# A change to a kernel

A Trainium2 kernel in Tile for eight cores. Each change is traced through the code before it is run; then its result is given, and at the end why.

## The inputs

From the reference program:

~~~python
kernel_name = 'mk_macaron_d1_jaxref_r8_f296b4'
~~~

The reference program's inputs, by name, type and shape, before any split over the cores:

~~~text
L0_attn_x: bfloat16 [4, 512, 128]
L0_attn_wq: bfloat16 [128, 16, 64]
L0_attn_bq: bfloat16 [16, 64]
L0_attn_wk: bfloat16 [128, 16, 64]
L0_attn_bk: bfloat16 [16, 64]
L0_attn_wv: bfloat16 [128, 16, 64]
L0_attn_bv: bfloat16 [16, 64]
L0_attn_wo: bfloat16 [16, 64, 128]
L0_attn_bo: bfloat16 [128]
L0_ffn_gate_w: bfloat16 [128, 8]
L0_ffn_gate_b: bfloat16 [8]
L0_ffn_w1: bfloat16 [8, 128, 512]
L0_ffn_b1: bfloat16 [8, 512]
L0_ffn_w2: bfloat16 [8, 512, 128]
L0_ffn_b2: bfloat16 [8, 128]
L0_ffn_ln_g: bfloat16 [128]
L0_ffn_ln_b: bfloat16 [128]
~~~

## The kernel

This version passes the check below.

~~~python
import concourse.bass as bass
from concourse import mybir
from concourse.libnrt import get_dma_mask_from_physical, logical_to_physical_core_id
AF = mybir.ActivationFunctionType
OP = mybir.AluOpType
BF = mybir.dt.bfloat16
F32 = mybir.dt.float32
ET = mybir.EngineType
EPS_LN = 1e-5
EPS_Z = 1e-6
TEMP = 0.9
NE = 8
def input_shard_spec():
    return {"L0_attn_x": ("core_a", ("core_b", "hbm"), None), "L0_attn_wo": (("core_b", "hbm"), None, None)}
def _route(arm, rank):
    lg = arm.logical
    node = arm.node_id_4
    me = logical_to_physical_core_id(lg, node, trn_type="TRN2")
    dst = logical_to_physical_core_id(lg - lg % 8 + rank, node, trn_type="TRN2")
    mask = get_dma_mask_from_physical(me, dst)
    return dict(pid=dst % 8, routing_id=arm.pa.rid, dma_engine_mask=mask), bin(mask).count("1")
def kernel(tc, ins, outs):
    nc = tc.nc
    V, S, G, T = nc.vector, nc.scalar, nc.gpsimd, nc.tensor
    out = outs[0]
    ins = {k: v[tuple(slice(None) for _ in v.shape)] for k, v in ins.items()}
    nosync = mybir.DependencyInfo(mybir.DependencyClass.NoSync, mybir.DependencyReason.DATA)
    def behind(i, after):
        tc.add_manual_dep(i.ins, after.ins.name, nosync, reason="issue order")
    with (
        tc.sbuf_pool(name="const", bufs=1) as cp,
        tc.sbuf_pool(name="work", bufs=4) as wp,
        tc.sbuf_pool(name="small", bufs=6) as sp,
        tc.psum_pool(name="big", bufs=4) as pbig,
        tc.psum_pool(name="py", bufs=2) as py,
        tc.psum_pool(name="pf", bufs=1) as pf,
        tc.psum_pool(name="pm", bufs=1) as pm,
    ):
        def row_bc(ap, n, p=128):
            return ap.rearrange("(o d) -> o d", o=1).to_broadcast([p, n])
        def ctile(shape, dt, name):
            return cp.tile(shape, dt, name=name)
        x0 = ctile([128, 2, 128], BF, "x0")
        w1s = ctile([128, NE, 512], BF, "w1s")
        w1 = ctile([128, NE, 512], BF, "w1")
        w2 = ctile([128, NE, 4, 128], BF, "w2")
        gwb = ctile([128, 8], BF, "gwb")
        g0b = ctile([128, 8], BF, "g0b")
        b2sb = ctile([8, 128], BF, "b2sb")
        lng_b = ctile([128, 128], BF, "lng_b")
        lnb_b = ctile([128, 128], BF, "lnb_b")
        bo_b = ctile([128, 128], BF, "bo_b")
        bq_r = ctile([64, 128], BF, "bq_r")
        mone = ctile([128, 1], F32, "mone")
        bkv = ctile([128, 512], BF, "bkv")
        wk = ctile([128, 1024], BF, "wk")
        wv = ctile([128, 1024], BF, "wv")
        wq = ctile([128, 1024], BF, "wq")
        wo = ctile([128, 2, 128], BF, "wo")
        wtile = ctile([128, 512], BF, "wtile")
        idf = ctile([128, 128], F32, "idf")
        idb = ctile([128, 128], BF, "idb")
        mt = ctile([128, 128], BF, "mt")
        mhalf = ctile([128, 1], F32, "mhalf")
        xn = ctile([128, 4, 128], F32, "xn")
        ones = ctile([128, 128], BF, "ones")
        dum = ctile([128, 1], F32, "dum")
        gw = ctile([128, 8], F32, "gw")
        gp = ctile([128, 128], F32, "gp")
        lnb_h = ctile([128, 128], F32, "lnb_h")
        ind = ctile([64, 4, 128], BF, "ind")
        selz = ctile([16, 8, 2, 64], BF, "selz")
        ksb = ctile([128, 2, 8, 16], BF, "ksb")
        kvp = ctile([128, 2, 4, 136], BF, "kvp")
        kvr = ctile([128, 2, 4, 136], BF, "kvr")
        kv2 = ctile([128, 2, 2, 128], F32, "kv2")
        kvs = ctile([128, 2, 128], BF, "kvs")
        w2s = ctile([128, 2, 2, 128], BF, "w2s")
        gath = ctile([128, 2, 8, 128], BF, "gath")
        x1 = ctile([128, 2, 128], F32, "x1")
        x2 = ctile([128, 2, 128], F32, "x2")
        x1b = ctile([128, 2, 128], F32, "x1b")
        xo = ctile([128, 2, 128], BF, "xo")
        xaT = ctile([128, 2, 128], BF, "xaT")
        km = ctile([128, 2, 1024], BF, "km")
        vv = ctile([128, 2, 1024], BF, "vv")
        qm = ctile([128, 2, 8, 128], BF, "qm")
        qz = ctile([128, 2, 8, 128], BF, "qz")
        W2 = ctile([128, 2, 8, 128], BF, "W2")
        late = [G.memset(bkv[:], 1.0), G.memset(bq_r[:], 1.0)]
        P = nc.sync
        def ld_w1(e):
            P.dma_start(out=w1s[:, e:e + 2], in_=ins["L0_ffn_w1"][e:e + 2].rearrange("e d f -> d e f"))
        def ld_w2(e):
            P.dma_start(out=w2[:, e:e + 2], in_=ins["L0_ffn_w2"][e:e + 2].rearrange("e (p j) d -> p e j d", j=4))
        P.dma_start(out=x0[:], in_=ins["L0_attn_x"].rearrange("b p d -> p b d"))
        ld_w1(0)
        P.dma_start(out=w1[127:128], in_=ins["L0_ffn_b1"].rearrange("(o e) f -> o e f", o=1))
        ld_w1(2)
        ld_w2(0)
        ld_w1(4)
        ld_w2(2)
        ld_w1(6)
        ld_w2(4)
        P.dma_start(out=b2sb[:], in_=ins["L0_ffn_b2"])
        ld_w2(6)
        P.dma_start(out=lng_b[:], in_=row_bc(ins["L0_ffn_ln_g"], 128))
        P.dma_start(out=lnb_b[:], in_=row_bc(ins["L0_ffn_ln_b"], 128))
        P.dma_start(out=wk[:], in_=ins["L0_attn_wk"].rearrange("f h d -> f (h d)"))
        P.dma_start(out=bkv[0:33:32], in_=ins["L0_attn_bk"].rearrange("(a h) d -> a (h d)", a=2))
        P.dma_start(out=bkv[64:97:32], in_=ins["L0_attn_bv"].rearrange("(a h) d -> a (h d)", a=2))
        P.dma_start(out=wv[:], in_=ins["L0_attn_wv"].rearrange("f h d -> f (h d)"))
        P.dma_start(out=bo_b[:], in_=row_bc(ins["L0_attn_bo"], 128))
        P.dma_start(out=wq[:], in_=ins["L0_attn_wq"].rearrange("f h d -> f (h d)"))
        bq_f = ins["L0_attn_bq"].rearrange("(c t) d -> c (t d)", t=2)
        P.dma_start(out=bq_r[0:4, :], in_=bq_f[0:4])
        P.dma_start(out=bq_r[32:36, :], in_=bq_f[4:8])
        P.dma_start(out=wo[:], in_=ins["L0_attn_wo"].rearrange("(c t) m f -> (t m) c f", t=2))
        class Blk:
            pass
        last_pow = [None]
        def rstd(mv):
            ve = sp.tile([128, 1], F32, name="ve")
            V.tensor_scalar(ve[:], mv[:, 1:2], EPS_LN, None, op0=OP.add)
            r = sp.tile([128, 1], F32, name="rstd")
            last_pow[0] = G.tensor_tensor(r[:], ve[:], mhalf[:], op=OP.pow)
            return r
        def stats(xap):
            st = sp.tile([128, 6], F32, name="st")
            V.bn_stats(st[:], xap)
            mv = sp.tile([128, 2], F32, name="mv")
            V.bn_aggr(mv[:], st[:])
            return mv, rstd(mv)
        def prep(e, act):
            ps = pbig.tile([128, 512], F32, name="big")
            T.matmul(ps[:], mt[:], w1s[:, e, :], start=True, stop=True)
            if act:
                S.copy(w1[0:127, e], ps[0:127])
            else:
                V.tensor_copy(w1[0:127, e], ps[0:127])
        def normed(k, i, xb, mv, r):
            V.tensor_scalar(xn[:, i, 0:127], xb[:, 0:127], mv[:, 0:1], r[:], op0=OP.subtract, op1=OP.mult)
            k.tp = pm.tile([128, 128], F32, name="m")
            T.transpose(k.tp[:], xn[:, i], idf[:])
            k.xT = wp.tile([128, 128], BF, name="xT")
            V.tensor_copy(k.xT[:], k.tp[:])
            k.xTf = wp.tile([128, 128], F32, name="xTf")
            S.copy(k.xTf[:], k.tp[:])
        def gates(k):
            lg = pm.tile([128, 8], F32, name="m")
            T.matmul(lg[:], k.xTf[:], gw[:], start=True, stop=True)
            yield
            u = sp.tile([128, 8], F32, name="u")
            V.tensor_copy(u[:], lg[:])
            yield
            mx = sp.tile([128, 8], F32, name="mx")
            V.max(mx[:], u[:])
            yield
            a = sp.tile([128, 8], F32, name="a")
            V.scalar_tensor_tensor(a[:], u[:], mx[:, 0:1], u[:], op0=OP.subtract, op1=OP.add)
            yield
            w = sp.tile([128, 8], F32, name="w")
            V.tensor_scalar(w[:], a[:], mx[:, 1:2], None, op0=OP.subtract)
            th = sp.tile([128, 8], F32, name="th")
            S.activation(th[:], w[:], AF.Tanh, scale=0.5 / TEMP)
            yield
            kh = sp.tile([128, 8], F32, name="kh")
            V.tensor_scalar(kh[:], u[:], mx[:, 1:2], 0.5, op0=OP.is_ge, op1=OP.mult)
            yield
            k.p = sp.tile([128, 8], F32, name="p")
            V.scalar_tensor_tensor(k.p[:], th[:], 1.0, kh[:], op0=OP.add, op1=OP.mult)
            k.acc = wp.tile([128, 128], F32, name="acc")
            yield
        def up(k, e):
            k.h = getattr(k, "h", {})
            hps = pbig.tile([128, 4, 128], F32, name="big")
            for j in range(4):
                T.matmul(hps[:, j], w1[:, e, :].rearrange("d (p j) -> d j p", j=4)[:, j, :], k.xT[:], start=True, stop=True, skip_group_check=True)
            k.h[e] = wp.tile([128, 4, 128], BF, name="hT")
            return S.activation(k.h[e][:], hps[:], AF.Gelu)
        def down(k, e, first):
            y = py.tile([128, 128], F32, name="y")
            for j in range(4):
                T.matmul(y[:], k.h[e][:, j], w2[:, e, j], start=(j == 0), stop=(j == 3))
            if first:
                V.tensor_scalar(k.acc[:], y[:], k.p[:, e:e + 1], None, op0=OP.mult)
            else:
                V.scalar_tensor_tensor(k.acc[:], y[:], k.p[:, e:e + 1], k.acc[:], op0=OP.mult, op1=OP.add)
        def pT(k):
            ptp = pm.tile([8, 128], F32, name="m")
            T.transpose(ptp[:], k.p[:], idf[:])
            k.pT = sp.tile([8, 128], BF, name="pT")
            V.tensor_copy(k.pT[:], ptp[:])
        def bias2(k):
            yb = py.tile([128, 128], F32, name="y")
            T.matmul(yb[:], k.pT[:], b2sb[:], start=True, stop=True)
            V.tensor_tensor(k.acc[:], yb[:], k.acc[:], op=OP.add)
        def finish(k, xres, dst):
            xb2 = wp.tile([128, 128], F32, name="xb2")
            G.tensor_tensor(xb2[:], xres, lnb_h[:], op=OP.add)
            mv, r = stats(k.acc[:])
            t = wp.tile([128, 128], F32, name="t")
            V.scalar_tensor_tensor(t[:], k.acc[:], mv[:, 0:1], gp[:], op0=OP.subtract, op1=OP.mult)
            yield
            V.scalar_tensor_tensor(dst, t[:], r[:], xb2[:], op0=OP.mult, op1=OP.add)
        def ln2(b):
            mv, r = stats(x1[:, b])
            G.tensor_tensor(x1b[:, b], x1[:, b], bo_b[:], op=OP.add)
            yield
            xnb = wp.tile([128, 128], BF, name="xnb")
            V.tensor_scalar(xnb[:], x1[:, b], mv[:, 0:1], r[:], op0=OP.subtract, op1=OP.mult)
            yield
            tp = pm.tile([128, 128], BF, name="m")
            T.transpose(tp[:], xnb[:], idb[:])
            V.tensor_copy(xaT[:, b], tp[:])
            yield
        def chain1(k, b):
            yield from finish(k, x0[:, b], x1[:, b])
            yield from ln2(b)
        def exps(ps):
            e = wp.tile([128, 512], BF, name="e")
            S.activation(e[:], ps, AF.Exp, bias=mone[:])
            return e
        def phi(dst, ps, e):
            V.scalar_tensor_tensor(dst, e[:], 1.0, ps, op0=OP.min, op1=OP.max)
        def kvmm(b, gs):
            pss = []
            for g in gs:
                ps = pbig.tile([128, 512], F32, name="big")
                pss.append(ps)
                n = 2 if g < 2 else 1
                T.matmul(ps[:], ones[32 * g:32 * g + n, :], bkv[32 * g:32 * g + n, :], start=True, stop=False, tile_position=(32 * g, 0), skip_group_check=True)
            for i, g in enumerate(gs):
                h = slice((g % 2) * 512, (g % 2) * 512 + 512)
                T.matmul(pss[i][:], xaT[:, b], (wk, wv)[g // 2][:, h], start=False, stop=True, skip_group_check=True)
            return pss
        def qmm(b):
            pss = []
            for h in range(2):
                ps = pbig.tile([128, 4, 128], F32, name="big")
                pss.append(ps)
                T.matmul(ps[:], bq_r[32 * h:32 * h + 5, :], ind[32 * h:32 * h + 5], start=True, stop=False, tile_position=(32 * h, 0), skip_group_check=True)
            for h in range(2):
                for c in range(4 * h, 4 * h + 4):
                    T.matmul(pss[h][:, c % 4], wq[:, c * 128:(c + 1) * 128], xaT[:, b], start=False, stop=True, skip_group_check=True)
            return [ps[:].rearrange("p c t -> p (c t)") for ps in pss]
        def qdst(b, h):
            return qm[:, b, 4 * h:4 * h + 4].rearrange("p c t -> p (c t)")
        def half(h):
            return slice(512 * h, 512 * h + 512)
        def kvacc(b):
            kvps = [py.tile([128, 4, 128], F32, name="y") for h in range(2)]
            for c in range(8):
                s = slice(c * 128, (c + 1) * 128)
                T.matmul(kvps[c // 4][:, c % 4], vv[:, b, s], km[:, b, s], start=True, stop=True, skip_group_check=True)
            ksp = pm.tile([128, 8], F32, name="m")
            for c in range(8):
                T.matmul(ksp[:, c:c + 1], km[:, b, c * 128:(c + 1) * 128], ones[:, 0:1], start=True, stop=True, skip_group_check=True)
            for h in range(2):
                V.tensor_copy(kvp[0:64, b, 2 * h:2 * h + 2, 0:128].rearrange("p q (c d) -> p q c d", c=2), kvps[h][0:64, :, 0:64].rearrange("p (q c) d -> p q c d", q=2))
                S.copy(kvp[64:128, b, 2 * h:2 * h + 2, 0:128].rearrange("p q (c d) -> p q c d", c=2), kvps[h][64:128, :, 64:128].rearrange("p (q c) d -> p q c d", q=2))
            V.tensor_copy(kvp[:, b, :, 128:136], ksp[:].unsqueeze(1).to_broadcast([128, 4, 8]))
        def kvsend(cc, b):
            for arm in tc.SwitchCoreId([ET.Pool], n=256):
                rank = arm.logical % 8
                tot = 0
                for d in (1, 2, 3, 0):
                    q = (rank + d) % 4
                    rt, n = _route(arm, rank // 4 * 4 + q)
                    tot += n
                    cc.remote_dma(kvr[:, b, rank % 4], kvp[:, b, q], remote_sem=cc.sems[b], **rt)
                cc.wait_inc(cc.sems[b], tot, acquire=[kvr[:, b]])
        def ksums(b):
            for t in range(2):
                r = slice(64 * t, 64 * t + 64)
                with nc.allow_low_precision("bf16 matmul operand"):
                    V.tensor_reduce(ksb[r, b].rearrange("p c h -> p (c h)")[:, t:127 + t:18], kvr[r, b, :, 128:136].rearrange("p s c -> p c s"), axis=mybir.AxisListType.X, op=OP.add)
        def kvsum(b):
            V.tensor_tensor(kv2[:, b], kvr[:, b, 0:2, 0:128], kvr[:, b, 2:4, 0:128], op=OP.add)
            V.tensor_tensor(kvs[:, b], kv2[:, b, 0], kv2[:, b, 1], op=OP.add)
        def w2mm(b):
            w2p = pm.tile([128, 2, 128], F32, name="m")
            for c in range(2):
                for t in range(2):
                    r = slice(64 * t, 64 * t + 64)
                    T.matmul(w2p[r, c], kvs[r, b, 64 * c:64 * c + 64], wo[r, c], start=True, stop=True, tile_position=(64 * t, 64 * t), skip_group_check=True)
            S.copy(w2s[:, b], w2p[:])
        def w2send(cc, b):
            for arm in tc.SwitchCoreId([ET.Pool], n=256):
                rank = arm.logical % 8
                tot = 0
                for d in (1, 2, 3, 0):
                    rt, n = _route(arm, rank // 4 * 4 + (rank + d) % 4)
                    tot += n
                    cc.remote_dma(W2[:, b, 2 * (rank % 4):2 * (rank % 4) + 2], w2s[:, b], remote_sem=cc.sems[4 + b], **rt)
                cc.wait_inc(cc.sems[4 + b], tot, acquire=[W2[:, b]])
        def zfac(b):
            den = pm.tile([128, 16], F32, name="m")
            for c in range(8):
                T.matmul(den[:], qm[:, b, c], ksb[:, b, c], start=(c == 0), stop=(c == 7))
            yield
            de = sp.tile([128, 16], F32, name="de")
            V.tensor_scalar(de[:], den[:], EPS_Z, None, op0=OP.add)
            z = sp.tile([128, 16], F32, name="z")
            V.reciprocal(z[:], de[:])
            zp = pm.tile([16, 128], F32, name="m")
            T.transpose(zp[:], z[:], idf[:])
            yield
            zT = sp.tile([16, 128], BF, name="zT")
            V.tensor_copy(zT[:], zp[:])
            zrs = []
            for h in range(2):
                zr = pbig.tile([128, 4, 128], F32, name="big")
                for c in range(4 * h, 4 * h + 4):
                    T.matmul(zr[:, c % 4], selz[:, c].rearrange("p t d -> p (t d)"), zT[:], start=True, stop=True, skip_group_check=True)
                zrs.append(zr)
            yield
            for h in range(2):
                V.tensor_tensor(qz[:, b, 4 * h:4 * h + 4], qm[:, b, 4 * h:4 * h + 4], zrs[h][:], op=OP.mult)
                yield
        def attn_out(b):
            at = py.tile([128, 128], F32, name="y")
            for c in range(8):
                T.matmul(at[:], qz[:, b, c], W2[:, b, c], start=(c == 0), stop=(c == 7))
            V.tensor_tensor(x2[:, b], at[:], x1b[:, b], op=OP.add)
        def run(g):
            for _ in g:
                pass
        def fill(n):
            ps = pf.tile([128, 512], F32, name="f")
            for _ in range(n):
                T.matmul(ps[:], wtile[:, 0:128], wtile[:], start=True, stop=True, skip_group_check=True)
        def step(g, n=1):
            for _ in range(n):
                next(g, None)
        with tc.manual_schedule(engines={ET.DVE, ET.Activation, ET.PE}):
            V.memset(idf[:], 0.0)
            i0 = G.affine_select(out=idf[:], in_=idf[:], pattern=[[-1, 128]], compare_op=OP.not_equal, fill=1.0, base=0, channel_multiplier=1)
            V.memset(wtile[:], 0.0)
            V.memset(dum[:], 0.0)
            S.activation(dum[:], dum[:], AF.Gelu)
            V.memset(mhalf[:], -0.5)
            V.memset(xn[:, :, 127:128], 1.0)
            V.memset(ones[:], 1.0)
            V.memset(g0b[:], 0.0)
            V.memset(mone[:], -1.0)
            V.tensor_copy(idb[:], idf[:])
            i1 = G.affine_select(out=mt[:], in_=idb[:], pattern=[[0, 128]], compare_op=OP.not_equal, fill=-1.0, base=-127, channel_multiplier=1)
            behind(G.dma_start(out=gwb[0:127], in_=ins["L0_ffn_gate_w"][0:127, :]), i0)
            behind(G.dma_start(out=g0b[0:127], in_=ins["L0_ffn_gate_w"][127:128, :].to_broadcast([127, 8])), i0)
            behind(G.dma_start(out=gwb[127:128], in_=ins["L0_ffn_gate_b"].rearrange("(o e) -> o e", o=1)), i0)
            V.memset(gath[:], 0.0)
            with tc.collective(replica_groups=[list(range(8))], shared_outs=[kvr[:], W2[:], gath[:]], sems=6) as cc:
                fill(9)
                kA, kB = Blk(), Blk()
                mA, rA = stats(x0[:, 0])
                mB, rB = stats(x0[:, 1])
                for m in late:
                    behind(m, last_pow[0])
                behind(G.memset(selz[:], 1.0), last_pow[0])
                G.affine_select(out=selz[:], in_=selz[:], pattern=[[-2, 8], [-1, 2], [0, 64]], compare_op=OP.is_equal, fill=0.0, base=0, channel_multiplier=1)
                behind(G.memset(ksb[:], 0.0), last_pow[0])
                behind(G.memset(ind[:], 1.0), last_pow[0])
                for g in (0, 32):
                    G.affine_select(out=ind[g:g + 4], in_=ind[g:g + 4], pattern=[[-1, 4], [0, 128]], compare_op=OP.is_equal, fill=0.0, base=0, channel_multiplier=1)
                prep(0, True)
                prep(1, True)
                normed(kA, 0, x0[:, 0], mA, rA)
                normed(kB, 1, x0[:, 1], mB, rB)
                V.tensor_tensor(gw[:], gwb[:], g0b[:], op=OP.subtract)
                gA, gB = gates(kA), gates(kB)
                chA, chB = chain1(kA, 0), chain1(kB, 1)
                seq = [(kA, 0), (kA, 1), (kB, 0), (kA, 2), (kB, 1)] + [(kA, e) for e in range(3, 8)] + [(kB, e) for e in range(2, 8)]
                def ffn(seq, hooks):
                    done = set()
                    LA = 2
                    for i in range(len(seq) + LA):
                        if i < len(seq):
                            up(*seq[i])
                        for f in hooks.get(i, ()):
                            f()
                        if i >= LA:
                            k, e = seq[i - LA]
                            down(k, e, id(k) not in done)
                            done.add(id(k))
                def consts():
                    V.tensor_scalar(gp[:], lng_b[:], 0.5, None, op0=OP.mult)
                    V.tensor_scalar(lnb_h[:], lnb_b[:], 0.5, None, op0=OP.mult)
                hooks = {}
                def hook(i, *fs):
                    hooks.setdefault(i, []).extend(fs)
                hook(0, lambda: prep(2, False), lambda: step(gA), lambda: step(gB))
                hook(1, lambda: prep(3, True), lambda: [step(g) for _ in range(6) for g in (gA, gB)])
                hook(2, lambda: prep(4, False))
                hook(3, lambda: prep(5, True))
                hook(4, lambda: prep(6, False))
                hook(6, lambda: prep(7, False))
                hook(7, lambda: consts())
                hook(8, lambda: pT(kA), lambda: pT(kB))
                hook(10, lambda: bias2(kA))
                hook(12, lambda: step(chA))
                hook(13, lambda: bias2(kB))
                hook(14, lambda: step(chA))
                hook(16, lambda: step(chA))
                hook(17, lambda: step(chA))
                ffn(seq, hooks)
                ka = kvmm(0, (0, 1))
                va = kvmm(0, (2, 3))
                eka = [exps(ka[h][:]) for h in range(2)]
                for h in range(2):
                    S.copy(vv[:, 0, half(h)], va[h][:])
                step(chB)
                phi(km[:, 0, half(0)], ka[0][:], eka[0])
                step(chB)
                phi(km[:, 0, half(1)], ka[1][:], eka[1])
                fill(6)
                kvacc(0)
                kvsend(cc, 0)
                step(chB)
                fill(1)
                qa = qmm(0)
                eqa = [exps(qa[h]) for h in range(2)]
                step(chB)
                kb = kvmm(1, (0, 1))
                ekb = [exps(kb[h][:]) for h in range(2)]
                fill(2)
                phi(qdst(0, 0), qa[0], eqa[0])
                phi(qdst(0, 1), qa[1], eqa[1])
                vb = kvmm(1, (2, 3))
                ksums(0)
                kvsum(0)
                zA = zfac(0)
                step(zA)
                w2mm(0)
                w2send(cc, 0)
                for h in range(2):
                    S.copy(vv[:, 1, half(h)], vb[h][:])
                fill(2)
                step(zA)
                phi(km[:, 1, half(0)], kb[0][:], ekb[0])
                fill(1)
                step(zA)
                phi(km[:, 1, half(1)], kb[1][:], ekb[1])
                step(zA, 2)
                fill(2)
                kvacc(1)
                kvsend(cc, 1)
                fill(2)
                attn_out(0)
                kA, kB = Blk(), Blk()
                mA, rA = stats(x2[:, 0])
                qb = qmm(1)
                eqb = [exps(qb[h]) for h in range(2)]
                phi(qdst(1, 0), qb[0], eqb[0])
                fill(5)
                normed(kA, 2, x2[:, 0], mA, rA)
                phi(qdst(1, 1), qb[1], eqb[1])
                gA = gates(kA)
                zB = zfac(1)
                fA, fB = finish(kA, x2[:, 0], xo[:, 0]), finish(kB, x2[:, 1], xo[:, 1])
                def store(b):
                    for arm in tc.SwitchCoreId([ET.Pool], n=256):
                        rank = arm.logical % 8
                        rt, n = _route(arm, 0)
                        cc.remote_dma(gath[:, b, rank], xo[:, b], remote_sem=cc.sems[2 + b], **rt)
                        if b == 1 and rank == 0:
                            tot = 0
                            me = logical_to_physical_core_id(arm.logical, arm.node_id_4, trn_type="TRN2")
                            for s in range(8):
                                src = logical_to_physical_core_id(arm.logical + s, arm.node_id_4, trn_type="TRN2")
                                tot += bin(get_dma_mask_from_physical(src, me)).count("1")
                            for i in range(2):
                                cc.wait_inc(cc.sems[2 + i], tot, acquire=[gath[:, i]])
                hooks = {}
                def frontB():
                    kB.mv, kB.r = stats(x2[:, 1])
                hook(1, lambda: run(gA), lambda: ksums(1), lambda: kvsum(1))
                hook(2, lambda: w2mm(1), lambda: w2send(cc, 1), lambda: step(zB))
                hook(3, lambda: step(zB, 2), lambda: pT(kA))
                hook(4, lambda: step(zB, 2), lambda: bias2(kA))
                hook(5, lambda: attn_out(1))
                hook(5, lambda: frontB())
                hook(7, lambda: normed(kB, 3, x2[:, 1], kB.mv, kB.r))
                hook(8, lambda: run(gB2()))
                hook(11, lambda: step(fA))
                hook(13, lambda: step(fA), lambda: store(0), lambda: pT(kB))
                hook(14, lambda: bias2(kB))
                def gB2():
                    return gates(kB)
                seq = [(kA, e) for e in range(8)] + [(kB, e) for e in range(8)]
                ffn(seq, hooks)
                run(fB)
                store(1)
        o = out.rearrange("b (q p) d -> b p q d", q=4)
        for b in range(2):
            for a in range(2):
                (nc.sync, nc.scalar)[a].dma_start(out=o[2 * a + b], in_=gath[:, b, 4 * a:4 * a + 4])
~~~

## The check

Each version is built for the chip and then run in the instruction-level simulator with its race detector on. The run must end, and the outputs must be finite and agree with the reference within bounds. A version can fail by a data race, a semaphore race, a deadlock, NaN or inf, wrong values, a read of memory that it has not written, or a refusal by the build. The simulator fills memory that was never written with NaN and refuses most reads of bytes that still belong to an earlier tile. Tile gives a tile its slot at its first write; tiles of one tag take their slots in the order in which the code first writes them, while other ready work may be reordered; a deadlock over slots is found when the kernel is built.

## Change 1, to the kernel above

~~~diff
--- before.py
+++ after.py
@@ -171,6 +171,34 @@
             V.scalar_tensor_tensor(k.p[:], th[:], 1.0, kh[:], op0=OP.add, op1=OP.mult)
             k.acc = wp.tile([128, 128], F32, name="acc")
             yield
+        def gates2(ka, kb):
+            bc = lambda ap: ap.to_broadcast([128, 2, 8])
+            lg = pm.tile([128, 2, 8], F32, name="m")
+            for i, k in enumerate((ka, kb)):
+                T.matmul(lg[:, i], k.xTf[:], gw[:], start=True, stop=True, skip_group_check=True)
+            u = sp.tile([128, 2, 8], F32, name="u2")
+            V.tensor_copy(u[:], lg[:])
+            yield
+            mx = sp.tile([128, 2, 8], F32, name="mx2")
+            for i in range(2):
+                V.max(mx[:, i], u[:, i])
+            t2 = sp.tile([128, 2, 8], F32, name="t2")
+            V.tensor_tensor(t2[:], u[:], bc(mx[:, :, 1:2]), op=OP.subtract)
+            t1 = sp.tile([128, 2, 8], F32, name="t1")
+            V.tensor_tensor(t1[:], u[:], bc(mx[:, :, 0:1]), op=OP.subtract)
+            w = sp.tile([128, 2, 8], F32, name="w2")
+            V.tensor_tensor(w[:], t1[:], t2[:], op=OP.add)
+            th = sp.tile([128, 2, 8], F32, name="th2")
+            S.activation(th[:], w[:], AF.Tanh, scale=0.5 / TEMP)
+            kh = sp.tile([128, 2, 8], F32, name="kh2")
+            V.tensor_scalar(kh[:], t2[:], 0.0, 0.5, op0=OP.is_ge, op1=OP.mult)
+            yield
+            p = sp.tile([128, 2, 8], F32, name="p2")
+            V.scalar_tensor_tensor(p[:], th[:], 1.0, kh[:], op0=OP.add, op1=OP.mult)
+            for i, k in enumerate((ka, kb)):
+                k.p = p[:, i]
+                k.acc = wp.tile([128, 128], F32, name="acc")
+            yield
         def up(k, e):
             k.h = getattr(k, "h", {})
             hps = pbig.tile([128, 4, 128], F32, name="big")
@@ -198,20 +226,34 @@
         def finish(k, xres, dst):
             xb2 = wp.tile([128, 128], F32, name="xb2")
             G.tensor_tensor(xb2[:], xres, lnb_h[:], op=OP.add)
-            mv, r = stats(k.acc[:])
+            st = sp.tile([128, 6], F32, name="st")
+            V.bn_stats(st[:], k.acc[:])
+            yield
+            mv = sp.tile([128, 2], F32, name="mv")
+            V.bn_aggr(mv[:], st[:])
+            yield
+            r = rstd(mv)
             t = wp.tile([128, 128], F32, name="t")
             V.scalar_tensor_tensor(t[:], k.acc[:], mv[:, 0:1], gp[:], op0=OP.subtract, op1=OP.mult)
             yield
             V.scalar_tensor_tensor(dst, t[:], r[:], xb2[:], op0=OP.mult, op1=OP.add)
+            yield
         def ln2(b):
-            mv, r = stats(x1[:, b])
+            st = sp.tile([128, 6], F32, name="st")
+            V.bn_stats(st[:], x1[:, b])
             G.tensor_tensor(x1b[:, b], x1[:, b], bo_b[:], op=OP.add)
+            yield
+            mv = sp.tile([128, 2], F32, name="mv")
+            V.bn_aggr(mv[:], st[:])
+            yield
+            r = rstd(mv)
             yield
             xnb = wp.tile([128, 128], BF, name="xnb")
             V.tensor_scalar(xnb[:], x1[:, b], mv[:, 0:1], r[:], op0=OP.subtract, op1=OP.mult)
             yield
             tp = pm.tile([128, 128], BF, name="m")
             T.transpose(tp[:], xnb[:], idb[:])
+            yield
             V.tensor_copy(xaT[:, b], tp[:])
             yield
         def chain1(k, b):
@@ -223,23 +265,26 @@
             return e
         def phi(dst, ps, e):
             V.scalar_tensor_tensor(dst, e[:], 1.0, ps, op0=OP.min, op1=OP.max)
-        def kvmm(b, gs):
+        def kvbias(gs):
             pss = []
             for g in gs:
                 ps = pbig.tile([128, 512], F32, name="big")
                 pss.append(ps)
                 n = 2 if g < 2 else 1
                 T.matmul(ps[:], ones[32 * g:32 * g + n, :], bkv[32 * g:32 * g + n, :], start=True, stop=False, tile_position=(32 * g, 0), skip_group_check=True)
-            for i, g in enumerate(gs):
+            return pss
+        def kvmain(b, gs, pss):
+            for ps, g in zip(pss, gs):
                 h = slice((g % 2) * 512, (g % 2) * 512 + 512)
-                T.matmul(pss[i][:], xaT[:, b], (wk, wv)[g // 2][:, h], start=False, stop=True, skip_group_check=True)
-            return pss
-        def qmm(b):
+                T.matmul(ps[:], xaT[:, b], (wk, wv)[g // 2][:, h], start=False, stop=True, skip_group_check=True)
+        def qbias():
             pss = []
             for h in range(2):
                 ps = pbig.tile([128, 4, 128], F32, name="big")
                 pss.append(ps)
                 T.matmul(ps[:], bq_r[32 * h:32 * h + 5, :], ind[32 * h:32 * h + 5], start=True, stop=False, tile_position=(32 * h, 0), skip_group_check=True)
+            return pss
+        def qmain(b, pss):
             for h in range(2):
                 for c in range(4 * h, 4 * h + 4):
                     T.matmul(pss[h][:, c % 4], wq[:, c * 128:(c + 1) * 128], xaT[:, b], start=False, stop=True, skip_group_check=True)
@@ -257,8 +302,9 @@
             for c in range(8):
                 T.matmul(ksp[:, c:c + 1], km[:, b, c * 128:(c + 1) * 128], ones[:, 0:1], start=True, stop=True, skip_group_check=True)
             for h in range(2):
-                V.tensor_copy(kvp[0:64, b, 2 * h:2 * h + 2, 0:128].rearrange("p q (c d) -> p q c d", c=2), kvps[h][0:64, :, 0:64].rearrange("p (q c) d -> p q c d", q=2))
-                S.copy(kvp[64:128, b, 2 * h:2 * h + 2, 0:128].rearrange("p q (c d) -> p q c d", c=2), kvps[h][64:128, :, 64:128].rearrange("p (q c) d -> p q c d", q=2))
+                for t in range(2):
+                    r = slice(64 * t, 64 * t + 64)
+                    S.copy(kvp[r, b, 2 * h:2 * h + 2, 0:128].rearrange("p q (c d) -> p q c d", c=2), kvps[h][r, :, 64 * t:64 * t + 64].rearrange("p (q c) d -> p q c d", q=2))
             V.tensor_copy(kvp[:, b, :, 128:136], ksp[:].unsqueeze(1).to_broadcast([128, 4, 8]))
         def kvsend(cc, b):
             for arm in tc.SwitchCoreId([ET.Pool], n=256):
@@ -295,7 +341,7 @@
                     cc.remote_dma(W2[:, b, 2 * (rank % 4):2 * (rank % 4) + 2], w2s[:, b], remote_sem=cc.sems[4 + b], **rt)
                 cc.wait_inc(cc.sems[4 + b], tot, acquire=[W2[:, b]])
         def zfac(b):
-            den = pm.tile([128, 16], F32, name="m")
+            den = pf.tile([128, 16], F32, name="f") if b else pm.tile([128, 16], F32, name="m")
             for c in range(8):
                 T.matmul(den[:], qm[:, b, c], ksb[:, b, c], start=(c == 0), stop=(c == 7))
             yield
@@ -303,21 +349,26 @@
             V.tensor_scalar(de[:], den[:], EPS_Z, None, op0=OP.add)
             z = sp.tile([128, 16], F32, name="z")
             V.reciprocal(z[:], de[:])
-            zp = pm.tile([16, 128], F32, name="m")
+            zp = pf.tile([16, 128], F32, name="f") if b else pm.tile([16, 128], F32, name="m")
             T.transpose(zp[:], z[:], idf[:])
             yield
             zT = sp.tile([16, 128], BF, name="zT")
             V.tensor_copy(zT[:], zp[:])
             zrs = []
             for h in range(2):
-                zr = pbig.tile([128, 4, 128], F32, name="big")
+                if b == 1 and h == 1:
+                    yield
+                zr = pf.tile([128, 4, 128], F32, name="f") if b else pbig.tile([128, 4, 128], F32, name="big")
                 for c in range(4 * h, 4 * h + 4):
                     T.matmul(zr[:, c % 4], selz[:, c].rearrange("p t d -> p (t d)"), zT[:], start=True, stop=True, skip_group_check=True)
                 zrs.append(zr)
-            yield
-            for h in range(2):
-                V.tensor_tensor(qz[:, b, 4 * h:4 * h + 4], qm[:, b, 4 * h:4 * h + 4], zrs[h][:], op=OP.mult)
-                yield
+                if b == 1:
+                    V.tensor_tensor(qz[:, b, 4 * h:4 * h + 4], qm[:, b, 4 * h:4 * h + 4], zrs[h][:], op=OP.mult)
+            yield
+            if b == 0:
+                for h in range(2):
+                    V.tensor_tensor(qz[:, b, 4 * h:4 * h + 4], qm[:, b, 4 * h:4 * h + 4], zrs[h][:], op=OP.mult)
+                    yield
         def attn_out(b):
             at = py.tile([128, 128], F32, name="y")
             for c in range(8):
@@ -351,7 +402,7 @@
             behind(G.dma_start(out=gwb[127:128], in_=ins["L0_ffn_gate_b"].rearrange("(o e) -> o e", o=1)), i0)
             V.memset(gath[:], 0.0)
             with tc.collective(replica_groups=[list(range(8))], shared_outs=[kvr[:], W2[:], gath[:]], sems=6) as cc:
-                fill(9)
+                fill(6)
                 kA, kB = Blk(), Blk()
                 mA, rA = stats(x0[:, 0])
                 mB, rB = stats(x0[:, 1])
@@ -365,10 +416,13 @@
                     G.affine_select(out=ind[g:g + 4], in_=ind[g:g + 4], pattern=[[-1, 4], [0, 128]], compare_op=OP.is_equal, fill=0.0, base=0, channel_multiplier=1)
                 prep(0, True)
                 prep(1, True)
+                V.tensor_tensor(gw[:], gwb[:], g0b[:], op=OP.subtract)
+                fill(1)
                 normed(kA, 0, x0[:, 0], mA, rA)
+                prep(2, True)
                 normed(kB, 1, x0[:, 1], mB, rB)
-                V.tensor_tensor(gw[:], gwb[:], g0b[:], op=OP.subtract)
-                gA, gB = gates(kA), gates(kB)
+                prep(3, False)
+                gAB = gates2(kA, kB)
                 chA, chB = chain1(kA, 0), chain1(kB, 1)
                 seq = [(kA, 0), (kA, 1), (kB, 0), (kA, 2), (kB, 1)] + [(kA, e) for e in range(3, 8)] + [(kB, e) for e in range(2, 8)]
                 def ffn(seq, hooks):
@@ -389,44 +443,49 @@
                 hooks = {}
                 def hook(i, *fs):
                     hooks.setdefault(i, []).extend(fs)
-                hook(0, lambda: prep(2, False), lambda: step(gA), lambda: step(gB))
-                hook(1, lambda: prep(3, True), lambda: [step(g) for _ in range(6) for g in (gA, gB)])
-                hook(2, lambda: prep(4, False))
-                hook(3, lambda: prep(5, True))
+                hook(0, lambda: step(gAB))
+                hook(1, lambda: step(gAB), lambda: prep(4, False))
+                hook(2, lambda: step(gAB), lambda: prep(5, False))
                 hook(4, lambda: prep(6, False))
-                hook(6, lambda: prep(7, False))
+                hook(5, lambda: prep(7, False))
                 hook(7, lambda: consts())
                 hook(8, lambda: pT(kA), lambda: pT(kB))
                 hook(10, lambda: bias2(kA))
                 hook(12, lambda: step(chA))
-                hook(13, lambda: bias2(kB))
-                hook(14, lambda: step(chA))
-                hook(16, lambda: step(chA))
-                hook(17, lambda: step(chA))
+                hook(13, lambda: step(chA, 2))
+                hook(14, lambda: bias2(kB))
+                hook(15, lambda: step(chA, 2))
+                hook(16, lambda: step(chA, 2))
+                kvA = []
+                hook(17, lambda: kvA.extend(kvbias((0, 1))))
                 ffn(seq, hooks)
-                ka = kvmm(0, (0, 1))
-                va = kvmm(0, (2, 3))
-                eka = [exps(ka[h][:]) for h in range(2)]
+                kvA += kvbias((2, 3))
+                step(chA, 2)
+                step(chB)
+                step(chA)
+                kvmain(0, (0, 1, 2, 3), kvA)
+                eka = [exps(kvA[h][:]) for h in range(2)]
                 for h in range(2):
-                    S.copy(vv[:, 0, half(h)], va[h][:])
+                    S.copy(vv[:, 0, half(h)], kvA[2 + h][:])
+                step(chB, 4)
+                phi(km[:, 0, half(0)], kvA[0][:], eka[0])
+                step(chB, 2)
+                phi(km[:, 0, half(1)], kvA[1][:], eka[1])
+                fill(2)
+                qa = qmain(0, qbias())
+                eqa = [exps(qa[h]) for h in range(2)]
                 step(chB)
-                phi(km[:, 0, half(0)], ka[0][:], eka[0])
-                step(chB)
-                phi(km[:, 0, half(1)], ka[1][:], eka[1])
-                fill(6)
                 kvacc(0)
                 kvsend(cc, 0)
+                kb = kvbias((0, 1))
                 step(chB)
-                fill(1)
-                qa = qmm(0)
-                eqa = [exps(qa[h]) for h in range(2)]
+                phi(qdst(0, 0), qa[0], eqa[0])
                 step(chB)
-                kb = kvmm(1, (0, 1))
+                kvmain(1, (0, 1), kb)
                 ekb = [exps(kb[h][:]) for h in range(2)]
-                fill(2)
-                phi(qdst(0, 0), qa[0], eqa[0])
                 phi(qdst(0, 1), qa[1], eqa[1])
-                vb = kvmm(1, (2, 3))
+                vb = kvbias((2, 3))
+                kvmain(1, (2, 3), vb)
                 ksums(0)
                 kvsum(0)
                 zA = zfac(0)
@@ -435,28 +494,31 @@
                 w2send(cc, 0)
                 for h in range(2):
                     S.copy(vv[:, 1, half(h)], vb[h][:])
-                fill(2)
+                fill(1)
                 step(zA)
                 phi(km[:, 1, half(0)], kb[0][:], ekb[0])
-                fill(1)
                 step(zA)
                 phi(km[:, 1, half(1)], kb[1][:], ekb[1])
-                step(zA, 2)
-                fill(2)
                 kvacc(1)
                 kvsend(cc, 1)
-                fill(2)
+                step(zA, 2)
+                qb = qmain(1, qbias())
+                eqb = [exps(qb[h]) for h in range(2)]
+                fill(1)
                 attn_out(0)
+                phi(qdst(1, 0), qb[0], eqb[0])
                 kA, kB = Blk(), Blk()
                 mA, rA = stats(x2[:, 0])
-                qb = qmm(1)
-                eqb = [exps(qb[h]) for h in range(2)]
-                phi(qdst(1, 0), qb[0], eqb[0])
-                fill(5)
+                phi(qdst(1, 1), qb[1], eqb[1])
+                ksums(1)
+                zB = zfac(1)
+                fill(2)
+                step(zB)
                 normed(kA, 2, x2[:, 0], mA, rA)
-                phi(qdst(1, 1), qb[1], eqb[1])
+                kvsum(1)
+                w2mm(1)
+                w2send(cc, 1)
                 gA = gates(kA)
-                zB = zfac(1)
                 fA, fB = finish(kA, x2[:, 0], xo[:, 0]), finish(kB, x2[:, 1], xo[:, 1])
                 def store(b):
                     for arm in tc.SwitchCoreId([ET.Pool], n=256):
@@ -474,16 +536,17 @@
                 hooks = {}
                 def frontB():
                     kB.mv, kB.r = stats(x2[:, 1])
-                hook(1, lambda: run(gA), lambda: ksums(1), lambda: kvsum(1))
-                hook(2, lambda: w2mm(1), lambda: w2send(cc, 1), lambda: step(zB))
-                hook(3, lambda: step(zB, 2), lambda: pT(kA))
-                hook(4, lambda: step(zB, 2), lambda: bias2(kA))
-                hook(5, lambda: attn_out(1))
+                hook(1, lambda: step(gA, 2), lambda: step(zB))
+                hook(2, lambda: run(gA), lambda: step(zB), lambda: pT(kA))
+                hook(3, lambda: step(zB, 2))
+                hook(4, lambda: attn_out(1), lambda: bias2(kA))
                 hook(5, lambda: frontB())
-                hook(7, lambda: normed(kB, 3, x2[:, 1], kB.mv, kB.r))
-                hook(8, lambda: run(gB2()))
-                hook(11, lambda: step(fA))
-                hook(13, lambda: step(fA), lambda: store(0), lambda: pT(kB))
+                hook(6, lambda: normed(kB, 3, x2[:, 1], kB.mv, kB.r))
+                hook(7, lambda: run(gB2()))
+                hook(10, lambda: step(fA))
+                hook(11, lambda: step(fA, 2))
+                hook(12, lambda: pT(kB))
+                hook(13, lambda: step(fA), lambda: store(0))
                 hook(14, lambda: bias2(kB))
                 def gB2():
                     return gates(kB)
~~~

### Trace

1. The diff, hunk by hunk.
 - `gates2`: both token blocks share one `lg` [128,2,8] (pm, tag m); eight new sp tags `u2`..`p2`; `k.p` becomes the AP `p[:, i]`.
 - `finish`, `ln2`: `stats` is unrolled, with more yields.
 - `kvmm`, `qmm` split into `kvbias`/`kvmain` and `qbias`/`qmain` (tag big, 4 slots).
 - `kvacc`: both 64-partition halves are copied by ScalarE.
 - `zfac(1)`: `den`, `zp` and `zr` move to pf, tag f, one slot.
 - Prologue: fewer fills, `gw` earlier, `prep(2)` and `prep(3)` before the FFN.
 - Hooks of the first FFN renumbered; the middle section reordered; `ksums(1)`, `kvsum(1)`, `w2mm(1)`, `w2send(1)` leave the hooks of the second FFN and come before it.

2. `gates2` values. The old `a` was (u-m0)+u and `w` was a-m1; the new `w` is (u-m0)+(u-m1), equal up to fp32 rounding. The old mask was u>=m1; the new one is `t2 >= 0.0` with t2 = u-m1, which is exactly 0 for the second maximum. `mx[:, :, 1:2]` is [128,2,1] and broadcasts its last dim to 8; size-1 broadcasting inside three dims also occurs on `ksp`. Every two-tensor VectorE operand here is SBUF starting at partition 0.
 Does the second `start=True` into `lg` destroy column block 0? The Trainium skill's PSUM page says first_mm clears bits over the bank, not data, and nothing accumulates later. Both blocks stay readable by `V.tensor_copy(u[:], lg[:])`.

3. `gates2` timing. Hook 0 writes `lg` and `u`, hook 1 produces `th` and `kh`, hook 2 sets `k.p` and `k.acc`. The first `down(kA, 0)` is at i=2, after that index's hooks; `down(kB, 0)` is at i=4. `pT` at hook 8 takes `k.p[:]` on an AP; partial slices of APs already occur (`bq_f[0:4]`), and [128,8] is the needed shape. New SBUF is eight tags of 6×64 B, 3 KiB: small.

4. Preps. Up indices: (kA,2) at 3, (kA,3) at 5, then (kA,4) at 6, (kA,5) at 7, (kA,6) at 8, (kA,7) at 9. `prep(4)` sits at hook 1, `prep(5)` at hook 2, `prep(6)` at hook 4, `prep(7)` at hook 5, and 0..3 before the loop. Each `w1[0:127, e]` is written before its reader. Moving `gw` up makes VectorE wait for the `gwb`/`g0b` DMAs; these depend on `i0` and an earlier memset only, so there is no loop back to VectorE.

5. Step counts of `chain1`. `finish` now yields 4 times, `ln2` 6: ten. chA: hook 12 one, 13 two, 15 two, 16 two, then 2 and 1: ten, the last being `V.tensor_copy(xaT[:, b], tp[:])` just before `kvmain(0, ...)`. chB: 1+4+2+1+1+1 = ten, ending just before `kvmain(1, (0, 1), kb)`. Is acc of kA complete at hook 12? Its last down, seq[9], runs at i=11 and bias2 at i=10: complete. kB finishes at i=17, before any chB step; its bias2 at 14 follows `pT`.

6. Slots of tag big. Could a bias tile wait for a reader that comes only later and depends on it? At hook 17 two tiles are taken, then two more: 4 live, the earlier `hps` tiles freed by Gelu. Both `exps` and the `vv` copies read them after `kvmain`, and both `phi` calls precede `qbias()`. Then qa (2) plus kb (2) = 4. Both qa tiles are read by `phi` before `vb = kvbias((2, 3))`: kb plus vb = 4. vb goes by ScalarE copies, kb[0] by `phi`, so `zr` (2) plus kb[1] makes 3. `qbias()` for block 1 follows `step(zA, 2)`, so 2 live. Never a fifth.

7. Split accumulation. Bias tiles wait longer for their main matmul. Between them PE writes py and pm banks, never the same bank, and each big tile holds one bank. The has_written bits set by the bias therefore stand, and the main product adds. PE matmuls complete in program order by the skill's TensorE page, so bias precedes main.

8. Tag m, one slot. `w2mm(0)` takes m while `den` of `zfac(0)` is unread: `de` is the next step. VectorE reaches `de` after `kvsum(0)` without needing `w2p`, so the slot frees. `ksp` is read by a VectorE copy that precedes the chB `xaT` copy; `tp` of chB is read after one `phi`, with no m tile between. In the second part: `tp` of kA, `w2p`, `lg`, `ptp` are each followed by their readers first.

9. Tag f, one slot. Does a `fill` fall between `den` and `de` of block 1? The order is `fill(2)`, `step(zB)` (den), normed, w2mm, FFN; no fill afterwards. Hook 1: `de`, `z`, `zp`. Hook 2: `zT`, `zr` 0, and immediately its `qz` product. Then the yield, and hook 3: `zr` 1 waits for the hook 2 product, emitted earlier on VectorE. Had both `zr` tiles been held as in block 0, one slot would lock; the in-loop `tensor_tensor` closes that. `qz[:, 1]` is whole before `attn_out(1)` at hook 4. One PSUM input per instruction: legal.

10. `zfac(0)` still has five yields; steps 1+1+1+2 = five before `attn_out(0)`. Both qm halves of block 0 are written before `step(zA)`, and both of block 1 before `zB` starts; `ksums` precedes `den` in each case.

11. `kvacc`. For t=0 the copy reads `kvps[h][0:64, :, 0:64]`, for t=1 `[64:128, :, 64:128]`: the same bytes as before, now one engine. The VectorE write to columns 128:136 is disjoint and reads `ksp`.

12. Collectives. `kvsend(1)`, then `w2send(1)`: sems 1 and 5, one use each, totals unchanged. Every arm sends before it waits. Could Pool enter `w2send(1)` ahead of the pow for x2[:,0]? `w2s[:, 1]` needs `kvsum(1)`, which follows `normed(kA)` on VectorE, which needs that pow: no. chB's pows are needed by `xaT[:, 1]`, and thus by `kvsend(1)`; `kvsend(0)` waits only for peers' sends, which every core issues first.

13. Second FFN. `run(gA)` at hook 2 sets `k.p` before `down(kA, 0)`. `pT(kA)` hook 2, bias2 hook 4, last kA down i=9, fA steps at 10, 11, 11, 13: four, and the fourth writes `xo[:, 0]` just before `store(0)`. `frontB` (5) follows `attn_out(1)` (4); normed at 6 precedes `up(kB, 0)` at 8; gates at 7 precede the down at 10; `run(fB)` exhausts before `store(1)`.

14. Weighing: no fault was found. The riskiest new access is the one-slot f chain of `zfac(1)`, closed by the product inside the `for h` loop before `zr` 1. Residual doubt lies in slot behaviour at build time. The forecast is a pass.

Verdict before the run: it passes the check (chance of passing: 85 in 100).

### Result

The version passed the check.

## Why change 1 passed

A near version deadlocked:

~~~text
concourse.bass_interp.DeadlockException: Deadlock detected!
Tile m_4627 (needed by I-4628, InstMatmult from kernel.py::144) is waiting for a slot of tag 'm' (without tag= or offset=, a tile's tag is its name) of pool 'pm' (bufs=1); all of that tag's slots are held by m_4614.
If the tiles on a line above must be live at the same time, raise bufs= for their tag or give some of them another tag.
Core 0, ins I-4630, InstTensorCopy from kernel.py::146 deadlocked waiting for instruction I-4628, InstMatmult from kernel.py::144 to complete in instruction I-4630
[cut]
~~~

From that version to this one:

~~~diff
--- before.py
+++ after.py
@@ -342,5 +342,5 @@
                 cc.wait_inc(cc.sems[4 + b], tot, acquire=[W2[:, b]])
         def zfac(b):
-            den = pm.tile([128, 16], F32, name="m")
+            den = pf.tile([128, 16], F32, name="f") if b else pm.tile([128, 16], F32, name="m")
             for c in range(8):
                 T.matmul(den[:], qm[:, b, c], ksb[:, b, c], start=(c == 0), stop=(c == 7))
@@ -350,5 +350,5 @@
             z = sp.tile([128, 16], F32, name="z")
             V.reciprocal(z[:], de[:])
-            zp = pm.tile([16, 128], F32, name="m")
+            zp = pf.tile([16, 128], F32, name="f") if b else pm.tile([16, 128], F32, name="m")
             T.transpose(zp[:], z[:], idf[:])
             yield
@@ -513,6 +513,6 @@
                 ksums(1)
                 zB = zfac(1)
+                fill(2)
                 step(zB)
-                fill(2)
                 normed(kA, 2, x2[:, 0], mA, rA)
                 kvsum(1)
~~~

The easiest place to break is `den` of `zfac(1)`. Its reader, `V.tensor_scalar(de[:], den[:], EPS_Z, ...)`, runs only at hook 1 of the second FFN, after `normed(kA, 2, ...)`, whose transpose takes tag `m` and whose copy stands earlier on VectorE.

The near version put `den` in `pm`, which has one slot. There `m_4614` is that `den` and `m_4627` is `k.tp`. The message puts the waiting InstMatmult at line 144 and the InstTensorCopy at line 146; counted back from the hunk of change 1 that starts at line 171, these are `T.transpose(k.tp[:], xn[:, i], idf[:])` and `V.tensor_copy(k.xT[:], k.tp[:])`. The numbers agree with the near version's order: after 4614 come the eight `den` matmuls, the tile and two matmuls of `fill(2)` and the `xn` instruction, twelve in all, and then 4627. I-4630 waits for I-4628, I-4628 waits for the slot, and the reader that would free the slot stands behind I-4630 in the fixed VectorE order.

`den = pf.tile([128, 16], F32, name="f") if b else ...` removes that hold. Tag `f` also has one slot, so `fill(2)` now precedes `step(zB)`; a fill after it would wait for `den` on PE, ahead of the transpose (not run). The rule comes from the message and the code: a tile in a one-slot tag must have its last reader ahead, in the fixed engine order, of anything that waits for that tag's next tile. In the original kernel `den` of block 1 came at hook 2, its reader at hook 3 before `pT(kA)`.

On a chip. No chip run of this version is shown, and a pass in the simulator leaves that open.

The trace in hindsight. Step 9 decided it: it asked whether a `fill` falls between `den` and `de` of block 1, found `fill(2)` before `step(zB)`, and found each `zr` read before the next is written. Step 8 closed tag `m` for the tiles that remain there.

Step 12 is false in "Every arm sends before it waits" and "`kvsend(0)` waits only for peers' sends": `cc.wait_inc` there executes nothing and holds no engine; later accesses of the acquired buffers, such as `kvr[:, 0]`, wait.

The run settles step 14's doubt about slots at build time. No step rested on left-out lines.

To carry over. When a generator's step is moved earlier under a manual schedule, find the reader of the tile it leaves open and list every tile of the same one-slot tag, fills included, that is written before that reader.
